# A change to a kernel

A Trainium2 kernel in raw Bass. Each change is traced through the code before it is run; then its result is given, and at the end why.

## The inputs

From the reference program:

~~~python
kernel_name = 'mk_flamingo_gated_d2_seqx_r8_112fb4'
~~~

The reference program's inputs, by name, type and shape:

~~~text
x: float32 [64, 64, 128]
ctx_1024: float32 [64, 64, 128]
g_xattn: float32 [2]
g_ffn: float32 [2]
L0_xattn_wq: float32 [128, 128]
L0_xattn_wk: float32 [128, 128]
L0_xattn_wv: float32 [128, 128]
L0_xattn_wo_w: float32 [128, 128]
L0_xattn_wo_b: float32 [128]
L0_ffn_gate_w: float32 [64, 128]
L0_ffn_gate_bias: float32 [64]
L0_ffn_Wg: float32 [64, 88, 128]
L0_ffn_Wu: float32 [64, 88, 128]
L0_ffn_Wd: float32 [64, 128, 88]
L0_ffn_Sg: float32 [176, 128]
L0_ffn_Su: float32 [176, 128]
L0_ffn_Sd: float32 [128, 176]
L1_xattn_W_q: float32 [128, 128]
L1_xattn_b_q: float32 [128]
L1_xattn_W_k: float32 [128, 128]
L1_xattn_b_k: float32 [128]
L1_xattn_W_v: float32 [128, 128]
L1_xattn_b_v: float32 [128]
L1_xattn_W_o: float32 [128, 128]
L1_xattn_b_o: float32 [128]
L1_ffn_Wg: float32 [128, 8]
L1_ffn_W1: float32 [8, 128, 512]
L1_ffn_b1: float32 [8, 512]
L1_ffn_W2: float32 [8, 512, 128]
L1_ffn_b2: float32 [8, 128]
~~~

## The kernel

This version passes the check below. Parts that the changes do not touch are left out, as marked.

~~~python
import numpy as np
from contextlib import ExitStack
import concourse.bass as bass
from concourse import mybir
ALU = mybir.AluOpType
ACT = mybir.ActivationFunctionType
AX = mybir.AxisListType
F32 = mybir.dt.float32
F32R = mybir.dt.float32r
BF16 = mybir.dt.bfloat16
P = 128
BATCH, SEQ, D = 64, 64, 128
TOK = BATCH * SEQ
HEADS, HD = 16, 8
EPS = 1e-5
MASKED = -1e30
GB = 4
GTOK = GB * SEQ
GROUPS = TOK // GTOK
LAGS = 8
STRIPS = 4
VW = 34
E0, I0, TOPK0, NG0, TOPG0 = 64, 88, 8, 8, 4
SHARED = 176
RSCALE = 2.5
# ... lines 26 to 29 left out
FTOK = 512
FGROUPS = TOK // FTOK
# ... lines 32 to 53 left out
def spread_rows(experts, rows, total):
    owner = np.arange(total) // rows
    one = (np.arange(experts)[:, None] == owner[None, :]).astype(np.float32)
    return np.concatenate([one, one])
def build(nc, A, out):
    x_dram = A["x"].rearrange("b s d -> (b s) d").rearrange("(t p) d -> p t d", p=P)
    out_dram = out.rearrange("b s d -> (b s) d").rearrange("(t p) d -> p t d", p=P)
    with ExitStack() as ctx:
        def sb(name, shape, dt=F32):
            return ctx.enter_context(nc.sbuf_tensor(name, shape, dt))
        def sem(name):
            return ctx.enter_context(nc.semaphore(name))
        bank = [ctx.enter_context(nc.psum_tensor(f"bank{i}", [P, 512], F32)) for i in range(8)]
        score = bank[0:4]
        w0, w1, w2, w3 = bank[4:8]
        x = sb("x", [P, TOK])
        xn2T = sb("xn2T", [P, TOK])
        rwT = sb("rwT", [P, TOK], F32R)
# ... lines 72 to 120 left out
        sc = sb("sc", [P, 2 * E0])
# ... lines 122 to 126 left out
        masked = sb("masked", [P, 2 * E0])
        top8 = sb("top8", [P, 2, 8])
        rest = sb("rest", [P, 2 * E0])
        wsel = sb("wsel", [P, 2 * E0])
        wsum = sb("wsum", [P, 2])
        rw = sb("rw", [P, 4 * E0])
        rwr = sb("rwr", [P, 2 * E0], F32R)
# ... lines 134 to 136 left out
        def layer_semaphores(L):
# ... lines 138 to 145 left out
            S = {name: sem(f"{name}{L}") for name in names}
# ... lines 147 to 151 left out
        block = ctx.enter_context(nc.Block())
        def first(value, n):
            return isinstance(value, int) and value == n
        held = {}
        def hold(eng, semaphore, value):
            eng.wait_ge(semaphore, value)
            if not isinstance(value, int):
                n = held.setdefault((eng.engine, semaphore.name), len(held))
                if eng.engine == mybir.EngineType.Pool:
                    eng.tensor_tensor(idle[:, n:n + 1], mhalf[:, 0:1], mhalf[:, 1:2], ALU.add)
                else:
                    eng.tensor_copy(idle[:, n:n + 1], cst[:, 0:1])
        def slots(eng, step):
            def has_group(j):
                return [0 <= j - lag < GROUPS for lag in range(LAGS)]
            for j in range(LAGS):
                step(j, j % 2, *has_group(j))
            with eng.Fori(0, (GROUPS - LAGS) // 2) as i:
                for h in range(2):
                    step(i * 2 + LAGS + h, h, *has_group(LAGS))
            for j in range(GROUPS, GROUPS + LAGS - 1):
                step(j, j % 2, *has_group(j))
        @block.sync
        def _(sp):
            sp.dma_start(cst[:], A["cst"]).then_inc(s_const, 16)
            S = layers[0]
            def small(L, S):
                pre = f"L{L}_"
                sp.dma_start(gates[:, 0:2], A["g_xattn"].rearrange("(a n) -> a n", a=1).to_broadcast([P, 2])).then_inc(S["weights"], 16)
                sp.dma_start(gates[:, 2:4], A["g_ffn"].rearrange("(a n) -> a n", a=1).to_broadcast([P, 2])).then_inc(S["weights"], 16)
                for n, s in enumerate(("q", "k")):
                    src = A[pre + "w" + s]
# ... lines 184 to 187 left out
                sp.dma_start(wr[:, 0:r.shape[1]], r).then_inc(S["weights"], 16)
                sp.dma_start(brow[:, 0, :], A[pre + "bo"].rearrange("(a n) -> a n", a=1).to_broadcast([P, P])).then_inc(S["weights"], 16)
                if L == 0:
                    sp.dma_start(brow[:, 1, 0:E0], A["L0_ffn_gate_bias"].rearrange("(a n) -> a n", a=1).to_broadcast([P, E0])).then_inc(S["weights"], 16)
                else:
                    sp.dma_start(brow[:, 1, :], A["L1_bv"].rearrange("(a n) -> a n", a=1).to_broadcast([P, P])).then_inc(S["weights"], 16)
                    sp.dma_start(bcol[:, 0:1], A["L1_bq"].rearrange("(n a) -> n a", a=1)).then_inc(S["weights"], 16)
                    sp.dma_start(bcol[:, 1:2], A["L1_bk"].rearrange("(n a) -> n a", a=1)).then_inc(S["weights"], 16)
# ... lines 196 to 207 left out
            sp.dma_start(wdn[:, 0:32 * P].rearrange("p (c d) -> p c d", d=P),
                         A["w2"].rearrange("(c p) d -> p c d", p=P)).then_inc(s_ffw, 16)
            sp.dma_start(b1[:], A["b1"]).then_inc(s_ffw, 16)
            for h in range(2):
# ... lines 212 to 215 left out
        N_SMALL = [9 * 16, 11 * 16]
        @block.tensor
        def _(pe):
            ident = cst[:, C_ID:C_ID + P]
            def attention(L):
                S = layers[L]
# ... lines 222 to 225 left out
                def step(j, par, n, f, m, v, b, c, r, k):
                    F, M, V, B, C, K = j - 1, j - 2, j - 3, j - 4, j - 5, j - 7
                    odd = 1 - par
                    def peeled(*js):
                        return isinstance(j, int) and j in js
                    def scores(u):
                        if u == 0:
                            pe.wait_ge(S["k_done"], M + 1)
                            pe.wait_ge(S["q_masked"], M + 1)
                        if not first(M, 0):
                            pe.wait_ge(S["probs"], M * 4 + (u - 3))
                        rows = slice(32 * u, 32 * u + 32)
                        for bb in range(GB):
                            for p in range(2):
                                c = (bb * 2 + p) * SEQ
                                mm = pe.matmul(score[u][:, c:c + SEQ], qm[rows, par, bb, 2 * p:2 * p + 2, :],
                                               kr[rows, par, bb * SEQ:(bb + 1) * SEQ],
                                               start=(bb == 0 and p == 0), stop=False, skip_group_check=True)
                        if L == 0:
                            mm = pe.matmul(score[u][:, :], idb[:], band[:].unsqueeze(1).to_broadcast([P, 8, 64]),
                                           start=False, stop=False, skip_group_check=True)
                        mm.then_inc(S["scores"], 1)
                    def shift(u):
                        pe.wait_ge(S["max_done"], M * 4 + (u + 1))
                        pe.matmul(score[u][:, :], idr[:], nmax[:, u, :].unsqueeze(2).to_broadcast([P, 8, 64]),
                                  start=False, stop=True, skip_group_check=True).then_inc(S["shifted"], 1)
                    def turn(u):
                        pe.wait_ge(S["probs"], V * 4 + (u + 1))
                        w = (w0, w3, w3, w3)[u]
                        if u == 0 and not (isinstance(j, int) and j - 2 >= GROUPS):
                            pe.wait_ge(S["k_read"], j - 1)
                        if u == 1 and k:
                            pe.wait_ge(S["rt_copied"], K + 1)
                        for bb in range(GB):
                            mm = pe.transpose(w[:, bb * P:(bb + 1) * P], work[:, u, bb * P:(bb + 1) * P], ident)
                        mm.then_inc(S["pt"], 1)
                    def values(u):
                        pe.wait_ge(S["pt_copied"], V * 4 + (u + 1))
                        w = w2
                        if u == 0:
                            pe.wait_ge(S["v_done" if L else "v_masked"], V + 1)
                        if not (u == 0 and first(V, 0)):
                            pe.wait_ge(S["o_done"], V * 4 + u)
                        for bb in range(GB):
                            mm = pe.matmul(w[:, bb * VW:(bb + 1) * VW], work2[:, u % 2, bb * P:(bb + 1) * P],
                                           vm[:, odd, bb, u, :], start=True, stop=True)
                        mm.then_inc(S["op"], 1)
                    def turn_x():
                        pe.wait_ge(S["xn"], F + 1)
                        if not v and not first(F, 0):
                            pe.wait_ge(S["k_read"], F)
                        for t in range(2):
                            mm = pe.transpose(w0[:, t * P:(t + 1) * P], xn[:, odd, t, :], ident)
                        mm.then_inc(S["xt"], 1)
                    def project(n, w, rhs, done):
                        for h in range(2 - L):
                            mm = pe.matmul(w[:, h * GTOK:(h + 1) * GTOK], wq[:, n, h * P:(h + 1) * P], rhs,
                                           start=True, stop=True)
                        mm.then_inc(done, 1)
                    def project_q():
                        pe.wait_ge(S["xt_copied"], F + 1)
                        project(0, w0, xnT[:, odd, :], S["qp"])
                    def project_k():
                        pe.wait_ge(S["ctx"][odd], (F - odd) * 16 + 32)
                        pe.wait_ge(S["q_read"], F + 1)
                        project(1, w0, ctxT[:, odd, :, 0, :], S["kp"])
                    def project_v():
                        if c:
                            pe.wait_ge(S["lg_read"], C + 1)
                        elif b:
                            pe.wait_ge(S["resid"], B + 1)
                        elif not first(F, 0):
                            pe.wait_ge(S["v_masked"], F)
                        for bb in range(GB):
                            mm = pe.matmul(w1[:, bb * P:(bb + 1) * P], ctxT[:, odd, bb, :, :], wv[:], start=True, stop=True)
                        mm.then_inc(S["vp"], 1)
                    def back_attn():
                        pe.wait_ge(S["o_done"], B * 4 + 4)
                        if peeled(GROUPS + 2, GROUPS + 3):
                            pe.wait_ge(S["lg_read"], C)
                        else:
                            pe.wait_ge(S["v_masked"], j - 1)
                        for bb in range(GB):
                            mm = pe.matmul(w1[:, bb * SEQ:(bb + 1) * SEQ], on[:, par, bb, :], cst[:, C_ID2:C_ID2 + 64],
                                           start=True, stop=True)
                        mm.then_inc(S["at"], 1)
                    def back_out():
                        pe.wait_ge(S["at_copied"], B + 1)
                        for t in range(2):
                            mm = pe.matmul(w1[:, t * P:(t + 1) * P], aT[:, t * P:(t + 1) * P], wo[:], start=True, stop=True)
                        mm.then_inc(S["y"], 1)
                    def back_turn():
                        pe.wait_ge(S["xn2"], C + 1)
                        if b:
                            pe.wait_ge(S["resid"], B + 1)
                        else:
                            pe.wait_ge(S["lg_read"], C)
                        for t in range(2):
                            mm = pe.transpose(w1[:, t * P:(t + 1) * P], xn2[:, t, :], ident)
                        mm.then_inc(S["x2t"], 1)
                    def back_logits():
                        pe.wait_ge(S["x2t_copied"], C + 1)
                        E = (E0, E1)[L]
                        for t in range(2):
                            mm = pe.matmul(w1[:, t * E:(t + 1) * E], ysb[:, t * P:(t + 1) * P], wr[:, 0:E], start=True, stop=True)
                        mm.then_inc(S["lg"], 1)
                    def back_weights():
                        E = (E0, E1)[L]
                        pe.wait_ge(S["route_v"], K + 1)
                        if not v:
                            pe.wait_ge(S["rt_copied"], K)
                        for t in range(2):
                            mm = pe.transpose(w3[0:2 * E, t * P:(t + 1) * P], rw[:, t * 2 * E:(t + 1) * 2 * E], ident)
                        mm.then_inc(S["rt"], 1)
                    if m: scores(0)
                    if k: back_weights()
                    if v: turn(0)
                    if b: back_attn()
                    if m: scores(1)
                    if v: values(0); turn(1)
                    if m: shift(0)
                    if b: back_out()
                    if f: turn_x()
                    if m: scores(2)
                    if v: values(1); turn(2)
                    if m: shift(1)
                    if f: project_q()
                    if c: back_turn()
                    if m: scores(3)
                    if v: values(2); turn(3)
                    if m: shift(2)
                    if f: project_k()
                    if c: back_logits()
                    if v: values(3)
                    if m: shift(3)
                    if f: project_v()
                slots(pe, step)
            def mixture(L):
                S = layers[L]
                chunks = (46, 32)[L]
                routed = (44, 32)[L]
                pe.wait_ge(s_ffw, (4 * 16, 9 * 16)[L])
                pe.wait_ge(s_sel, 16 * (L + 1))
                pe.wait_ge(S["x2_kept"], GROUPS)
                pe.wait_ge(S["rt_copied"], GROUPS)
                pe.wait_ge(S["x2t_copied"], GROUPS)
                pe.wait_ge(S["o_done"], GROUPS * 4)
                with pe.Fori(0, FGROUPS) as g:
                    k0 = g * chunks
                    toks = bass.ds(g * FTOK, FTOK)
                    def at(c):
                        return c * P if c <= routed else routed * P + (c - routed) * (SHARED // 2)
                    def down(c):
                        rows = SHARED // 2 if (L == 0 and c >= routed) else P
                        pe.wait_ge(S["hid"], k0 + (c + 1))
                        pe.matmul(bank[6][:, :], wdn[0:rows, c * P:(c + 1) * P], work2[0:rows, c % 3, :],
                                  start=(c == 0), stop=(c == chunks - 1 and L == 0), skip_group_check=True).then_inc(S["down"], 1)
                    for c in range(chunks):
                        rows = SHARED // 2 if (L == 0 and c >= routed) else P
                        if c >= 2:
                            pe.wait_ge(S["act"], k0 + (c - 1))
                            if L == 1:
                                pe.wait_ge(S["hid"], k0 + (c - 1))
                        pe.matmul(bank[c % 2][0:rows, :], wup[:, at(c):at(c) + rows], xn2T[:, toks],
                                  start=True, stop=True).then_inc(S["gate"], 1)
                        if L == 0:
                            if c >= 2:
                                pe.wait_ge(S["prod"], k0 + (c - 1))
                            pe.matmul(bank[2 + c % 2][0:rows, :], wup[:, ROWS0 + at(c):ROWS0 + at(c) + rows], xn2T[:, toks],
                                      start=True, stop=True).then_inc(S["up"], 1)
                        if c < routed:
                            if c >= 2 and L == 0:
                                pe.wait_ge(S["hid"], k0 + (c - 1))
                            lhsT = sel[:, c * P:(c + 1) * P] if L == 0 else sel1[:, (c // 4) * P:(c // 4 + 1) * P]
                            pe.matmul(bank[4 + c % 2][:, :], lhsT, rwT[0:lhsT.shape[0], toks],
                                      start=True, stop=True).then_inc(S["spread"], 1)
                        if c >= 2:
                            down(c - 2)
                    down(chunks - 2)
                    down(chunks - 1)
                    if L:
                        pe.matmul(bank[6][:, :], b2[:], rwT[0:2 * E1, toks].bitcast(F32), start=False, stop=True,
                                  skip_group_check=True).then_inc(S["down"], 1)
                    pe.wait_ge(S["y_copied"], g + 1)
                    for t in range(4):
                        mm = pe.transpose(bank[7][:, t * P:(t + 1) * P], ysb[:, t * P:(t + 1) * P], cst[:, C_ID:C_ID + P])
                    mm.then_inc(S["yt"], 1)
                    pe.wait_ge(S["x_done"], g + 1)
            for L in range(2):
# ... lines 415 to 417 left out
        def _(act):
            for L in range(2):
                S = layers[L]
                E = (E0, E1)[L]
# ... lines 422 to 424 left out
                def step(j, par, n, f, m, v, b, c, r, k):
                    F, M, V, B, C, K = j - 1, j - 2, j - 3, j - 4, j - 5, j - 7
                    odd = 1 - par
                    def load_context():
                        if not (first(j, 0) or first(j, 1)):
                            act.wait_ge(S["vp"], j - 1)
                        src = A["ctxT"][:, bass.ds(j * GTOK, GTOK)].rearrange("d (b s) -> d b s", s=SEQ)
                        for u in range(2):
                            act.dma_start(ctxT[:, par, :, u, :], src).then_inc(S["ctx"][par], 16)
                    def copy_turned(u):
                        act.wait_ge(S["pt"], V * 4 + (u + 1))
                        act.activation(work2[:, u % 2, :], (w0, w3, w3, w3)[u][:, :], ACT.Copy).then_inc(S["pt_copied"], 1)
                    def exps(u):
                        act.wait_ge(S["shifted"], M * 4 + (u + 1))
                        act.activation(work[:, u, :], score[u][:, :], ACT.Exp, scale=scale).then_inc(S["probs"], 1)
                    def keep_weights():
                        act.wait_ge(S["rt"], K + 1)
                        act.activation(rwT[0:2 * E, bass.ds(K * GTOK, GTOK)], w3[0:2 * E, 0:GTOK], ACT.Copy).then_inc(S["rt_copied"], 1)
                    def copy_attn():
                        act.wait_ge(S["at"], B + 1)
                        act.activation(aT[:], w1[:, 0:GTOK], ACT.Copy).then_inc(S["at_copied"], 1)
                    def copy_xn():
                        act.wait_ge(S["xt"], F + 1)
                        act.activation(xnT[:, odd, :], w0[:, 0:GTOK], ACT.Copy).then_inc(S["xt_copied"], 1)
                    def copy_xn2():
                        if isinstance(C, int) and C > 0:
                            act.wait_ge(S["x2_kept"], C)
                        act.wait_ge(S["x2t"], C + 1)
                        act.activation(ysb[:, 0:GTOK], w1[:, 0:GTOK], ACT.Copy).then_inc(S["x2t_copied"], 1)
                    def mask_queries():
                        if L == 0:
                            act.wait_ge(S["q_roped"], F + 1)
                        else:
                            act.wait_ge(S["qp"], F + 1)
                            if first(F, 0):
                                act.wait_ge(S["prep"], 1)
                        for h in range(4):
                            if L == 0:
                                a = act.activation(qm[:, odd, :, h, :], qr[:].rearrange("p (b s) -> p b s", s=SEQ), ACT.Copy,
                                                   scale=cst[:, C_HM + h:C_HM + h + 1])
                            else:
                                a = act.activation(qm[:, odd, :, h, :], w0[:, 0:GTOK].rearrange("p (b s) -> p b s", s=SEQ), ACT.Identity,
                                                   bias=bq4[:, h:h + 1], scale=cst[:, C_HM + h:C_HM + h + 1])
                        a.then_inc(S["q_masked"], 1)
                    def read_logits():
                        if L == 1 and not first(C, 0):
                            act.wait_ge(S["p2v"], C)
                        act.wait_ge(S["lg"], C + 1)
                        if L == 0:
                            act.activation(sg[:], w1[:, 0:2 * E0], ACT.Exp, scale=-1.0).then_inc(S["lg_read"], 1)
                        else:
                            act.activation(sg[:, 0:2 * E1], w1[:, 0:2 * E1], ACT.Copy).then_inc(S["lg_read"], 1)
                    def keep_xn2():
                        act.wait_ge(S["x2t_copied"], C + 1)
                        act.activation(xn2T[:, bass.ds(C * GTOK, GTOK)], ysb[:, 0:GTOK], ACT.Copy).then_inc(S["x2_kept"], 1)
                    if n: load_context()
                    if k: keep_weights()
                    if v: copy_turned(0)
                    if b: copy_attn()
                    if v: copy_turned(1)
                    if m: exps(0)
                    if f: copy_xn()
                    if v: copy_turned(2)
                    if m: exps(1)
                    if f and L == 1: mask_queries()
                    if c: copy_xn2()
                    if v: copy_turned(3)
                    if m: exps(2)
                    if c: read_logits(); keep_xn2()
                    if f and L == 0: mask_queries()
                    if m: exps(3)
                    if c and L == 1:
                        act.wait_ge(S["v2a"], C + 1)
                        act.activation(sc[:, 0:2 * E1], choice[:, 0:2 * E1], ACT.Exp).then_inc(S["a2v"], 1)
                slots(act, step)
                chunks = (46, 32)[L]
                routed = (44, 32)[L]
                with act.Fori(0, FGROUPS) as g:
                    for c in range(chunks):
                        rows = SHARED // 2 if (L == 0 and c >= routed) else P
                        act.wait_ge(S["gate"], g * chunks + (c + 1))
                        if c >= 2:
                            act.wait_ge(S["hid"] if L else S["prod"], g * chunks + (c - 1))
                        if L == 0:
                            act.activation(work[0:rows, c % 2, :], bank[c % 2][0:rows, :], ACT.Silu).then_inc(S["act"], 1)
                        else:
                            act.activation(work[:, c % 2, :], bank[c % 2][:, :], ACT.Gelu_apprx_tanh,
                                           bias=b1[:, c:c + 1]).then_inc(S["act"], 1)
                    act.wait_ge(S["down"], (g + 1) * (chunks + L))
                    act.activation(ysb[:], bank[6][:, :], ACT.Copy).then_inc(S["y_copied"], 1)
        @block.vector
        def _(dve):
# ... lines 517 to 521 left out
            dve.tensor_copy(vm[:, :, :, :, 32:34].rearrange("p a b s c -> p (a b s) c"),
                            cst[:, C_JM:C_JM + 2].unsqueeze(1).to_broadcast([P, 2 * GB * STRIPS, 2])).then_inc(s_ones, 1)
            for L in range(2):
                S = layers[L]
                E = (E0, E1)[L]
                dve.wait_ge(S["tanh"], 1)
                dve.tensor_scalar(gbo[:], brow[:, 0, :], gates[:, L:L + 1], None, ALU.mult)
                if L:
                    dve.tensor_tensor(bvm[:].rearrange("p (s c) -> p s c", c=32), brow[:, 1, :].rearrange("p (s c) -> p s c", c=32),
                                      cst[:, C_VM:C_VM + 32].unsqueeze(1).to_broadcast([P, 4, 32]), ALU.mult)
                dve.tensor_scalar(bq4[:], cst[:, C_HM:C_HM + 4], bcol[:, 0:1] if L else 0.0, None, ALU.mult).then_inc(S["prep"], 1)
                def step(j, par, n, f, m, v, b, c, r, k):
                    F, M, V, B, C, R = j - 1, j - 2, j - 3, j - 4, j - 5, j - 6
                    odd = 1 - par
                    def norm_stats():
                        for t in range(2):
                            a = dve.bn_stats(st[:, par, t, :], x[:, bass.ds(j * GTOK + t * P, P)])
                        a.then_inc(S["stats"], 1)
                        hold(dve, S["stats"], j + 1)
                        for t in range(2):
                            a = dve.bn_aggr(mv[:, par, t, :], st[:, par, t, :])
                        a.then_inc(S["varp"], 1)
                    def norm_apply():
                        dve.wait_ge(S["rstd"], j * 2 + 2)
                        for t in range(2):
                            a = dve.tensor_scalar(xn[:, par, t, :], x[:, bass.ds(j * GTOK + t * P, P)],
                                                  mv[:, par, t, 0:1], rs[:, par, t:t + 1], ALU.subtract, ALU.mult)
                        a.then_inc(S["xn"], 1)
                    def max_rows(u):
                        dve.wait_ge(S["scores"], M * 4 + (u + 1))
                        dve.tensor_reduce(nmax[:, u, :], score[u][:].rearrange("p (a k) -> p a k", k=SEQ), AX.X, ALU.max,
                                          negate=True).then_inc(S["max_done"], 1)
                    def outs(u):
                        w = w2
                        dve.wait_ge(S["op"], V * 4 + (u + 1))
                        o = w[:, 0:GB * VW].rearrange("p (b c) -> p b c", c=VW)
                        dve.reciprocal(rden[:, odd, :, :], o[:, :, 32:34]).then_inc(S["rden"], 1)
                        dve.wait_ge(S["rden"], V * 4 + (u + 1))
                        dve.tensor_tensor(rdm[:, odd, :, :, :], rden[:, odd, :, :].unsqueeze(3).to_broadcast([P, GB, 2, 2]),
                                          cst[:, C_JM:C_JM + 2].unsqueeze(1).unsqueeze(1).to_broadcast([P, GB, 2, 2]),
                                          ALU.mult).then_inc(S["rdm"], 1)
                        dve.wait_ge(S["rdm"], V * 4 + (u + 1))
                        dve.tensor_tensor(on[:, odd, :, 32 * u:32 * u + 32].rearrange("p b (h d) -> p b h d", d=HD),
                                          o[:, :, 0:32].rearrange("p b (h d) -> p b h d", d=HD),
                                          rdm[:, odd, :, :, :].rearrange("p b q r -> p b (q r)").unsqueeze(3).to_broadcast([P, GB, 4, HD]),
                                          ALU.mult).then_inc(S["o_done"], 1)
                    def rotate(n, w, ready, read):
                        dve.wait_ge(ready, F + 1)
                        if n == 0:
                            if not first(F, 0):
                                dve.wait_ge(S["q_roped"], F)
                        else:
                            if not first(F, 0):
                                dve.wait_ge(S["k_done"], F)
                        for h in range(2):
                            a = dve.tensor_tensor(rope[:, 2 * n + h, :].rearrange("p (b s) -> p b s", s=SEQ),
                                                  w[:, h * GTOK:(h + 1) * GTOK].rearrange("p (b s) -> p b s", s=SEQ),
                                                  cst[:, C_COS + 64 * h:C_COS + 64 * h + 64].unsqueeze(1).to_broadcast([P, GB, 64]),
                                                  ALU.mult)
                        a.then_inc(read, 1)
                    def mask_values():
                        dve.wait_ge(S["vp"], F + 1)
                        dve.tensor_tensor(vm[:, odd, :, :, 0:32],
                                          w1[:].rearrange("p (b s c) -> p b s c", b=GB, c=32),
                                          cst[:, C_VM:C_VM + 32].unsqueeze(1).unsqueeze(1).to_broadcast([P, GB, 4, 32]),
                                          ALU.mult).then_inc(S["v_masked"], 1)
                    def residual():
                        dve.wait_ge(S["y"], B + 1)
                        dve.wait_ge(S["xb"], B + 1)
                        xs = x[:, bass.ds(B * GTOK, GTOK)]
                        dve.scalar_tensor_tensor(xs, w1[:, 0:GTOK], gates[:, L:L + 1], xb[:, par, :], ALU.mult, ALU.add).then_inc(S["resid"], 1)
                        hold(dve, S["resid"], B + 1)
                        for t in range(2):
                            a = dve.bn_stats(st2[:, t, :], x[:, bass.ds(B * GTOK + t * P, P)])
                        a.then_inc(S["stats2"], 1)
                        hold(dve, S["stats2"], B + 1)
                        for t in range(2):
                            a = dve.bn_aggr(mv2[:, par, t, :], st2[:, t, :])
                        a.then_inc(S["varp2"], 1)
                    def norm2_apply():
                        dve.wait_ge(S["rstd2"], C * 2 + 2)
                        for t in range(2):
                            a = dve.tensor_scalar(xn2[:, t, :], x[:, bass.ds(C * GTOK + t * P, P)],
                                                  mv2[:, odd, t, 0:1], rs2[:, odd, t:t + 1], ALU.subtract, ALU.mult)
                        a.then_inc(S["xn2"], 1)
                    def route_scores():
                        dve.wait_ge(S["lg_read"], C + 1)
                        dve.tensor_scalar(sc[:], sg[:], 1.0, None, ALU.add).then_inc(S["v2a"], 1)
                        dve.wait_ge(S["v2a"], C * 3 + 1)
                        dve.reciprocal(sc[:], sc[:]).then_inc(S["v2a"], 1)
                        dve.wait_ge(S["v2a"], C * 3 + 2)
                        dve.tensor_tensor(choice[:].rearrange("p (t e) -> p t e", e=E0), sc[:].rearrange("p (t e) -> p t e", e=E0),
                                          brow[:, 1, 0:E0].unsqueeze(1).to_broadcast([P, 2, E0]), ALU.add).then_inc(S["v2a"], 1)
                        hold(dve, S["v2a"], C * 3 + 3)
                        for g in range(16):
                            a = dve.max(gtop[:, g, :], choice[:, g * 8:(g + 1) * 8])
                        a.then_inc(S["v2p"], 1)
                    def route_logits():
                        lg = sg[:, 0:2 * E1].rearrange("p (t e) -> p t e", e=E1)
                        dve.wait_ge(S["lg_read"], C + 1)
                        dve.tensor_reduce(top8[:, 0, 0:2], lg, AX.X, ALU.max).then_inc(S["v2p"], 1)
                        dve.wait_ge(S["v2p"], C + 1)
                        dve.tensor_tensor(choice[:, 0:2 * E1].rearrange("p (t e) -> p t e", e=E1), lg,
                                          top8[:, 0, 0:2].unsqueeze(2).to_broadcast([P, 2, E1]), ALU.subtract).then_inc(S["v2a"], 1)
                    def route_weights():
                        steps = (10, 5)[L]
                        n = [0]
                        def link(ins):
                            n[0] += 1
                            ins.then_inc(S["chain"], 1)
                            hold(dve, S["chain"], R * steps + n[0])
                        ws = wsel[:, 0:2 * E]
                        wt = ws.rearrange("p (t e) -> p t e", e=E)
                        parts = rw[:, 0:4 * E].rearrange("p (t a e) -> p t a e", t=2, a=2)
                        kept = rwr[:, 0:2 * E]
                        hold(dve, S["p2v"], R + 1)
                        if not first(R, 0):
                            hold(dve, S["rt"], R)
                        if L == 0:
                            for t in range(2):
                                ch = masked[:, t * E:(t + 1) * E]
                                link(dve.max(top8[:, t, :], ch))
                                link(dve.match_replace(rest[:, t * E:(t + 1) * E], top8[:, t, :], ch, MASKED))
                            link(dve.scalar_tensor_tensor(ws, rest[:], MASKED * 0.5, sc[:], ALU.is_lt, ALU.mult))
                        else:
                            dve.wait_ge(S["a2v"], R + 1)
                            link(dve.tensor_tensor(ws, sc[:, 0:2 * E], masked[:, 0:2 * E], ALU.mult))
                        link(dve.tensor_reduce(wsum[:], wt, AX.X, ALU.add))
                        if L == 0:
                            link(dve.tensor_scalar(wsum[:], wsum[:], 1e-20, None, ALU.add))
                        link(dve.reciprocal(wsum[:], wsum[:]))
                        link(dve.scalar_tensor_tensor(wt, wt, (RSCALE, 1.0)[L], wsum[:].unsqueeze(2).to_broadcast([P, 2, E]),
                                                      ALU.mult, ALU.mult))
                        link(dve.tensor_copy(kept, ws))
                        dve.tensor_copy(parts[:, :, 0, :], kept.bitcast(F32).rearrange("p (t e) -> p t e", e=E))
                        dve.tensor_tensor(parts[:, :, 1, :], wt, kept.bitcast(F32).rearrange("p (t e) -> p t e", e=E),
                                          ALU.subtract).then_inc(S["route_v"], 1)
                        assert n[0] == steps, n[0]
                    def bias_keys():
                        dve.wait_ge(S["kp"], F + 1)
                        dve.tensor_scalar(kr[:, odd, :], w0[:, 0:GTOK], bcol[:, 1:2], None, ALU.add).then_inc(S["k_done"], 1)
                    if c: norm2_apply()
                    if m: max_rows(0)
                    if n: norm_stats()
                    if m: max_rows(1)
                    if v: outs(0)
                    if b: residual()
                    if m: max_rows(2)
                    if v: outs(1)
                    if f and L == 0: rotate(0, w0, S["qp"], S["q_read"])
                    if m: max_rows(3)
                    if v: outs(2)
                    if f and L == 0: rotate(1, w0, S["kp"], S["k_read"])
                    if f and L == 1: bias_keys()
                    if v: outs(3)
                    if f: mask_values()
                    if n: norm_apply()
                    if r: route_weights()
                    if c and L == 0: route_scores()
                    if c and L == 1: route_logits()
                slots(dve, step)
                chunks = (46, 32)[L]
                routed = (44, 32)[L]
                dve.wait_ge(S["pt_copied"], GROUPS * 4)
                with dve.Fori(0, FGROUPS) as g:
                    k0 = g * chunks
                    def weigh(c):
                        if L == 0:
                            dve.wait_ge(S["prod"], k0 + (c + 1))
                        else:
                            dve.wait_ge(S["act"], k0 + (c + 1))
                        dve.wait_ge(S["spread"], g * routed + (c + 1))
                        if c >= 3:
                            dve.wait_ge(S["down"], g * (chunks + L) + (c - 2))
                        src = work[:, 2 + c % 2, :] if L == 0 else work[:, c % 2, :]
                        dve.tensor_tensor(work2[:, c % 3, :], src, bank[4 + c % 2][:, :], ALU.mult).then_inc(S["hid"], 1)
                    for c in range(chunks):
                        if L == 0:
# ... lines 700 to 702 left out
                            dve.tensor_tensor(work[0:rows, 2 + c % 2, :], work[0:rows, c % 2, :], bank[2 + c % 2][0:rows, :],
                                              ALU.mult).then_inc(S["prod"], 1)
                            if c >= routed:
                                dve.wait_ge(S["prod"], k0 + (c + 1))
# ... lines 707 to 711 left out
                    xs = x[:, bass.ds(g * FTOK, FTOK)]
                    dve.scalar_tensor_tensor(xs, bank[7][:, :], gates[:, 2 + L:3 + L], xs, ALU.mult, ALU.add).then_inc(S["x_done"], 1)
                dve.wait_ge(S["x_done"], FGROUPS)
        @block.gpsimd
        def _(pool):
# ... lines 717 to 719 left out
            for L in range(2):
                S = layers[L]
# ... lines 722 to 724 left out
                def step(j, par, n, f, m, v, b, c, r, k):
                    F, V, B, R = j - 1, j - 3, j - 4, j - 6
                    odd = 1 - par
                    def add_bias():
                        if not (first(V, 0) or first(V, 1)):
                            pool.wait_ge(S["resid"], V - 1)
                        pool.tensor_tensor(xb[:, odd, :].rearrange("p (t d) -> p t d", d=P),
                                           x[:, bass.ds(V * GTOK, GTOK)].rearrange("p (t d) -> p t d", d=P),
                                           gbo[:].unsqueeze(1).to_broadcast([P, 2, P]), ALU.add).then_inc(S["xb"], 1)
                    def deviation(varp, rstd, group, var, plus, inverse):
                        hold(pool, varp, group + 1)
                        pool.tensor_scalar(plus, var, EPS, None, ALU.add).then_inc(rstd, 1)
                        pool.wait_ge(rstd, group * 2 + 1)
                        pool.tensor_tensor(inverse, plus, mhalf[:], ALU.pow).then_inc(rstd, 1)
                    def rope_queries():
                        pool.wait_ge(S["q_read"], F + 1)
                        if not first(F, 0):
                            pool.wait_ge(S["q_masked"], F)
                        pool.tensor_tensor(qr[:], rope[:, 0, :], rope[:, 1, :], ALU.add).then_inc(S["q_roped"], 1)
                    def rope_keys():
                        pool.wait_ge(S["k_read"], F + 1)
                        pool.tensor_tensor(kr[:, odd, :], rope[:, 2, :], rope[:, 3, :], ALU.add).then_inc(S["k_done"], 1)
                    def bias_values():
                        pool.wait_ge(S["v_masked"], F + 1)
                        vals = vm[:, odd, :, :, 0:32]
                        pool.tensor_tensor(vals, vals, bvm[:].rearrange("p (s c) -> p s c", c=32).unsqueeze(1).to_broadcast([P, GB, 4, 32]),
                                           ALU.add).then_inc(S["v_done"], 1)
                    if r and L == 0:
                        pool.wait_ge(S["v2p"], R + 1)
# ... lines 754 to 761 left out
                    if f and L == 1: bias_values()
                def ranks(link, val):
                    for t in range(2):
                        vj = val[:, t * 8:t * 8 + 8].unsqueeze(1).to_broadcast([P, 8, 8])
# ... lines 766 to 779 left out
                def route0(B):
                    n = [0]
                    def link(ins):
                        n[0] += 1
                        ins.then_inc(S["route_p"], 1)
                        hold(pool, S["route_p"], B * 14 + n[0])
                    link(pool.tensor_tensor(gsum[:], gtop[:, :, 0], gtop[:, :, 1], ALU.add))
# ... lines 787 to 790 left out
                    pool.tensor_tensor(masked[:].rearrange("p (g e) -> p g e", e=8), choice[:].rearrange("p (g e) -> p g e", e=8),
                                       rank[:].unsqueeze(2).to_broadcast([P, 16, 8]), ALU.mult).then_inc(S["p2v"], 1)
                    assert n[0] == 14, n[0]
                def route1(B):
                    n = [0]
                    def link(ins):
                        n[0] += 1
                        ins.then_inc(S["route_p"], 1)
                        hold(pool, S["route_p"], B * 12 + n[0])
                    ranks(link, sg)
                    if not first(B, 0):
                        hold(pool, S["route_v"], B)
                    pool.tensor_scalar(masked[:, 0:16], rank[:], 2.0, None, ALU.is_lt).then_inc(S["p2v"], 1)
                    assert n[0] == 12, n[0]
                slots(pool, step)
def kernel(**inputs):
    import concourse.bacc as _bacc
    from concourse.bass_utils import run_bass_kernel_spmd as _run
    I = {k: np.asarray(v) for k, v in inputs.items()}
# ... lines 810 to 832 left out
    for name, v in a.items():
        v = np.ascontiguousarray(v)
        arrays[f"in_{name}"] = v
        args[name] = nc.dram_tensor(f"in_{name}", v.shape, mybir.dt.from_np(v.dtype), kind="ExternalInput").ap()
    out = nc.dram_tensor("out_0", (BATCH, SEQ, D), F32, kind="ExternalOutput").ap()
# ... lines 838 to 841 left out
~~~

## The check

Each version is built for the chip and then run in the instruction-level simulator with its race detector on. The run must end, and the outputs must be finite and agree with the reference within bounds. A version can fail by a data race, a semaphore race, a deadlock, NaN or inf, wrong values, a read of memory that it has not written, or a refusal by the build. The simulator fills memory that was never written with NaN and refuses most reads of bytes that still belong to an earlier tile. The race detector takes semaphore waits and drains, with what follows from them, as order. Queue order serves between TensorE's matmuls and transposes, except in the row-tile case below; on another engine it does not order a compute instruction's write after an earlier compute instruction's read, whatever the distance. It also counts as data races, when nothing orders them, two engines on one PSUM bank and 32-partition quadrant, reads included; two matmuls from different row tiles of one tiling mode into one bank and quadrant; and two Pool instructions in which different Q7 cores both read or both write the same 16 partitions, the cores being counted from each operand's start partition. A wait on an engine's compute instruction covers its earlier compute instructions. Most reads of SBUF or PSUM bytes last written under another tensor's name are refused, padding included.

## Change 1, to the kernel above

~~~diff
--- before.py
+++ after.py
@@ -252,10 +252,10 @@
                     def turn(u):
                         pe.wait_ge(S["probs"], V * 4 + (u + 1))
                         w = (w0, w3, w3, w3)[u]
-                        if u == 0 and not (isinstance(j, int) and j - 2 >= GROUPS):
+                        if u == 0 and not (isinstance(j, int) and j < 8):
+                            pe.wait_ge(S["rt_copied"], K)
+                        elif u == 0:
                             pe.wait_ge(S["k_read"], j - 1)
-                        if u == 1 and k:
-                            pe.wait_ge(S["rt_copied"], K + 1)
                         for bb in range(GB):
                             mm = pe.transpose(w[:, bb * P:(bb + 1) * P], work[:, u, bb * P:(bb + 1) * P], ident)
                         mm.then_inc(S["pt"], 1)
@@ -332,13 +332,14 @@
                     def back_weights():
                         E = (E0, E1)[L]
                         pe.wait_ge(S["route_v"], K + 1)
-                        if not v:
+                        if f:
+                            pe.wait_ge(S["k_read"], F + 1)
+                        elif not v:
                             pe.wait_ge(S["rt_copied"], K)
                         for t in range(2):
-                            mm = pe.transpose(w3[0:2 * E, t * P:(t + 1) * P], rw[:, t * 2 * E:(t + 1) * 2 * E], ident)
+                            mm = pe.transpose(w0[0:2 * E, t * P:(t + 1) * P], rw[:, t * 2 * E:(t + 1) * 2 * E], ident)
                         mm.then_inc(S["rt"], 1)
                     if m: scores(0)
-                    if k: back_weights()
                     if v: turn(0)
                     if b: back_attn()
                     if m: scores(1)
@@ -359,6 +360,7 @@
                     if v: values(3)
                     if m: shift(3)
                     if f: project_v()
+                    if k: back_weights()
                 slots(pe, step)
             def mixture(L):
                 S = layers[L]
@@ -439,7 +441,7 @@
                         act.activation(work[:, u, :], score[u][:, :], ACT.Exp, scale=scale).then_inc(S["probs"], 1)
                     def keep_weights():
                         act.wait_ge(S["rt"], K + 1)
-                        act.activation(rwT[0:2 * E, bass.ds(K * GTOK, GTOK)], w3[0:2 * E, 0:GTOK], ACT.Copy).then_inc(S["rt_copied"], 1)
+                        act.activation(rwT[0:2 * E, bass.ds(K * GTOK, GTOK)], w0[0:2 * E, 0:GTOK], ACT.Copy).then_inc(S["rt_copied"], 1)
                     def copy_attn():
                         act.wait_ge(S["at"], B + 1)
                         act.activation(aT[:], w1[:, 0:GTOK], ACT.Copy).then_inc(S["at_copied"], 1)
@@ -478,7 +480,6 @@
                         act.wait_ge(S["x2t_copied"], C + 1)
                         act.activation(xn2T[:, bass.ds(C * GTOK, GTOK)], ysb[:, 0:GTOK], ACT.Copy).then_inc(S["x2_kept"], 1)
                     if n: load_context()
-                    if k: keep_weights()
                     if v: copy_turned(0)
                     if b: copy_attn()
                     if v: copy_turned(1)
@@ -493,6 +494,7 @@
                     if c: read_logits(); keep_xn2()
                     if f and L == 0: mask_queries()
                     if m: exps(3)
+                    if k: keep_weights()
                     if c and L == 1:
                         act.wait_ge(S["v2a"], C + 1)
                         act.activation(sc[:, 0:2 * E1], choice[:, 0:2 * E1], ACT.Exp).then_inc(S["a2v"], 1)
@@ -604,59 +606,74 @@
                             a = dve.tensor_scalar(xn2[:, t, :], x[:, bass.ds(C * GTOK + t * P, P)],
                                                   mv2[:, odd, t, 0:1], rs2[:, odd, t:t + 1], ALU.subtract, ALU.mult)
                         a.then_inc(S["xn2"], 1)
-                    def route_scores():
+                    def score_one():
                         dve.wait_ge(S["lg_read"], C + 1)
                         dve.tensor_scalar(sc[:], sg[:], 1.0, None, ALU.add).then_inc(S["v2a"], 1)
+                    def score_two():
                         dve.wait_ge(S["v2a"], C * 3 + 1)
                         dve.reciprocal(sc[:], sc[:]).then_inc(S["v2a"], 1)
+                    def score_three():
                         dve.wait_ge(S["v2a"], C * 3 + 2)
                         dve.tensor_tensor(choice[:].rearrange("p (t e) -> p t e", e=E0), sc[:].rearrange("p (t e) -> p t e", e=E0),
                                           brow[:, 1, 0:E0].unsqueeze(1).to_broadcast([P, 2, E0]), ALU.add).then_inc(S["v2a"], 1)
+                    def score_four():
                         hold(dve, S["v2a"], C * 3 + 3)
                         for g in range(16):
                             a = dve.max(gtop[:, g, :], choice[:, g * 8:(g + 1) * 8])
                         a.then_inc(S["v2p"], 1)
-                    def route_logits():
+                    def score_logits():
                         lg = sg[:, 0:2 * E1].rearrange("p (t e) -> p t e", e=E1)
                         dve.wait_ge(S["lg_read"], C + 1)
                         dve.tensor_reduce(top8[:, 0, 0:2], lg, AX.X, ALU.max).then_inc(S["v2p"], 1)
                         dve.wait_ge(S["v2p"], C + 1)
                         dve.tensor_tensor(choice[:, 0:2 * E1].rearrange("p (t e) -> p t e", e=E1), lg,
                                           top8[:, 0, 0:2].unsqueeze(2).to_broadcast([P, 2, E1]), ALU.subtract).then_inc(S["v2a"], 1)
-                    def route_weights():
-                        steps = (10, 5)[L]
-                        n = [0]
-                        def link(ins):
-                            n[0] += 1
-                            ins.then_inc(S["chain"], 1)
-                            hold(dve, S["chain"], R * steps + n[0])
-                        ws = wsel[:, 0:2 * E]
-                        wt = ws.rearrange("p (t e) -> p t e", e=E)
+                    ws = wsel[:, 0:2 * E]
+                    wt = ws.rearrange("p (t e) -> p t e", e=E)
+                    kept = rwr[:, 0:2 * E]
+                    links = (8, 5)[L]
+                    def pick_one():
+                        hold(dve, S["p2v"], R + 1)
+                        for t in range(2):
+                            a = dve.max(top8[:, t, :], masked[:, t * E:(t + 1) * E])
+                        a.then_inc(S["chain"], 1)
+                    def pick_two():
+                        hold(dve, S["chain"], R * links + 1)
+                        for t in range(2):
+                            a = dve.match_replace(rest[:, t * E:(t + 1) * E], top8[:, t, :], masked[:, t * E:(t + 1) * E], MASKED)
+                        a.then_inc(S["chain"], 1)
+                    def pick_three():
+                        dve.wait_ge(S["chain"], R * links + 2)
+                        dve.scalar_tensor_tensor(ws, rest[:], MASKED * 0.5, sc[:], ALU.is_lt, ALU.mult).then_inc(S["chain"], 1)
+                    def pick_best_two():
+                        dve.wait_ge(S["a2v"], R + 1)
+                        dve.wait_ge(S["p2v"], R + 1)
+                        dve.tensor_tensor(ws, sc[:, 0:2 * E], masked[:, 0:2 * E], ALU.mult).then_inc(S["chain"], 1)
+                    def weigh_one():
+                        dve.wait_ge(S["chain"], R * links + links - 4 - (L == 0))
+                        dve.tensor_reduce(wsum[:], wt, AX.X, ALU.add).then_inc(S["chain"], 1)
+                    def weigh_two():
+                        if L == 0:
+                            dve.wait_ge(S["chain"], R * links + links - 4)
+                            dve.tensor_scalar(wsum[:], wsum[:], 1e-20, None, ALU.add).then_inc(S["chain"], 1)
+                    def weigh_three():
+                        dve.wait_ge(S["chain"], R * links + links - 3)
+                        dve.reciprocal(wsum[:], wsum[:]).then_inc(S["chain"], 1)
+                    def weigh_four():
+                        hold(dve, S["chain"], R * links + links - 2)
+                        dve.scalar_tensor_tensor(wt, wt, (RSCALE, 1.0)[L], wsum[:].unsqueeze(2).to_broadcast([P, 2, E]),
+                                                 ALU.mult, ALU.mult).then_inc(S["chain"], 1)
+                    def weigh_five():
+                        dve.wait_ge(S["chain"], R * links + links - 1)
+                        dve.tensor_copy(kept, ws).then_inc(S["chain"], 1)
+                    def weigh_six():
                         parts = rw[:, 0:4 * E].rearrange("p (t a e) -> p t a e", t=2, a=2)
-                        kept = rwr[:, 0:2 * E]
-                        hold(dve, S["p2v"], R + 1)
+                        dve.wait_ge(S["chain"], R * links + links)
                         if not first(R, 0):
-                            hold(dve, S["rt"], R)
-                        if L == 0:
-                            for t in range(2):
-                                ch = masked[:, t * E:(t + 1) * E]
-                                link(dve.max(top8[:, t, :], ch))
-                                link(dve.match_replace(rest[:, t * E:(t + 1) * E], top8[:, t, :], ch, MASKED))
-                            link(dve.scalar_tensor_tensor(ws, rest[:], MASKED * 0.5, sc[:], ALU.is_lt, ALU.mult))
-                        else:
-                            dve.wait_ge(S["a2v"], R + 1)
-                            link(dve.tensor_tensor(ws, sc[:, 0:2 * E], masked[:, 0:2 * E], ALU.mult))
-                        link(dve.tensor_reduce(wsum[:], wt, AX.X, ALU.add))
-                        if L == 0:
-                            link(dve.tensor_scalar(wsum[:], wsum[:], 1e-20, None, ALU.add))
-                        link(dve.reciprocal(wsum[:], wsum[:]))
-                        link(dve.scalar_tensor_tensor(wt, wt, (RSCALE, 1.0)[L], wsum[:].unsqueeze(2).to_broadcast([P, 2, E]),
-                                                      ALU.mult, ALU.mult))
-                        link(dve.tensor_copy(kept, ws))
+                            dve.wait_ge(S["rt"], R)
                         dve.tensor_copy(parts[:, :, 0, :], kept.bitcast(F32).rearrange("p (t e) -> p t e", e=E))
                         dve.tensor_tensor(parts[:, :, 1, :], wt, kept.bitcast(F32).rearrange("p (t e) -> p t e", e=E),
                                           ALU.subtract).then_inc(S["route_v"], 1)
-                        assert n[0] == steps, n[0]
                     def bias_keys():
                         dve.wait_ge(S["kp"], F + 1)
                         dve.tensor_scalar(kr[:, odd, :], w0[:, 0:GTOK], bcol[:, 1:2], None, ALU.add).then_inc(S["k_done"], 1)
@@ -668,17 +685,29 @@
                     if b: residual()
                     if m: max_rows(2)
                     if v: outs(1)
+                    if r and L == 0: pick_one()
                     if f and L == 0: rotate(0, w0, S["qp"], S["q_read"])
+                    if r and L == 0: pick_two()
                     if m: max_rows(3)
+                    if r and L == 0: pick_three()
+                    if r and L == 1: pick_best_two()
                     if v: outs(2)
+                    if r: weigh_one()
                     if f and L == 0: rotate(1, w0, S["kp"], S["k_read"])
                     if f and L == 1: bias_keys()
+                    if r: weigh_two()
+                    if c and L == 0: score_one()
+                    if c and L == 1: score_logits()
+                    if r: weigh_three()
                     if v: outs(3)
+                    if r: weigh_four()
+                    if c and L == 0: score_two()
+                    if r: weigh_five()
                     if f: mask_values()
+                    if r: weigh_six()
+                    if c and L == 0: score_three()
                     if n: norm_apply()
-                    if r: route_weights()
-                    if c and L == 0: route_scores()
-                    if c and L == 1: route_logits()
+                    if c and L == 0: score_four()
                 slots(dve, step)
                 chunks = (46, 32)[L]
                 routed = (44, 32)[L]
~~~

### Trace

1. Hunks in order.
- `turn`: for u=0 and j≥8 the wait is `rt_copied` ≥ K; for j<8 it stays `k_read` ≥ j-1. The u=1 wait on `rt_copied` goes.
- `back_weights`: waits `k_read` ≥ F+1 if f, `rt_copied` ≥ K if neither f nor v; output moves from w3 (bank 7) to w0 (bank 4); the call moves to the end of the PE step.
- `keep_weights`: reads w0 and moves behind `exps(3)`.
- DVE: `route_scores` and `route_weights` are split into pieces, with `chain` counted by `links` = 8 or 5 (was 10 or 5), and `route_logits` becomes `score_logits`. The `rt` wait moves into `weigh_six`; `sc`, `choice`, `top8`, `rest`, `wsel`, `wsum`, `rwr`, `rw` are touched.
- The pieces are interleaved with `outs`, `rotate`, `mask_values` and `norm_apply`.

2. Trips. GROUPS = 4096/256 = 16. Steps run 0..7 static, 8..15 in the loop, 16..22 static. f is 1..16, v 3..18, c 5..20, r 6..21, k 7..22.

3. Is w0 free when `back_weights` writes? At j=7, f holds, so it waits `k_read` ≥ 7, the DVE read of group 6's key projection. ACT's `copy_xn` read precedes through `xt_copied` in `project_q`. In a middle trip j=10 it waits 10, again this step's key read. At j=17 f is false and v true: no added wait, but the last w0 writer is `turn(0)`, whose ACT reader is covered by `values(0)` with `pt_copied` ≥ V*4+1, earlier on PE. Step 16's weights were covered by `turn(0)` at 17: `rt_copied` ≥ 10, K at step 16 being 9. At j=19 `elif not v` waits `rt_copied` ≥ 12, reached by step 18. Closed.

4. Is w0 free for `turn(0)`? At j=7 it waits `k_read` ≥ 6, step 6's read, and no weights exist yet. At j=8 it waits `rt_copied` ≥ 1, from step 7. The key read of step 7 is covered because step 7's `back_weights` waited on it before its transposes. At j=18 it waits 11, reached by step 17. `turn_x` follows `values(0)` whenever v holds, so ACT's read of w0 is over. Bank 4 has no open collision.

5. w3 lost its `rt_copied` wait. Its writers in the attention are now only `turn(1..3)`. `turn(1)` in the next step follows `values(3)`, which waited `pt_copied` ≥ V*4+4; within a step `values(1)` and `values(2)` do the same. Closed.

6. In layer 1 no printed line increments `k_read`; `bias_keys` increments `k_done`. `turn_x` in layer 1 also waits `S["k_read"]`, so the dictionary must supply it, in omitted lines of `layer_semaphores`. The deciding line is left out; no fault is established.

7. Chain counts. Layer 0: picks 1, 2, 3, then `weigh_one` 4, two 5, three 6, four 7, five 8. The waits are 8-4-1=3, 4, 5, 6, 7, 8: each names the preceding producer. Layer 1: pick 1, weigh 2, 3, 4, 5, with waits 5-4-0=1, 2, 3, 4, 5. Each of the `for t` pairs increments on its second instruction, which covers the first. Values at R=3, layer 0: base 24, `weigh_one` waits 27. Correct.

8. Does `score_one` destroy `sc` before `pick_three` reads it? Layer 0: `pick_three` reads group R, `score_one` writes group R+1 later in the same step. DVE queue order alone would not do. `weigh_one` waits the increment of `pick_three`, and stands between them. Closed. `score_three` overwrites `choice`: Pool's read ended before `p2v` ≥ R+1, held by `pick_one`; the earlier `dve.max` reads precede `v2p`, on which Pool waits. `gtop` closes the same way.

9. The early `hold(dve, S["rt"], R)` is gone; what protects `wsel`, `rwr` and `rw`? `rw` is written only in `weigh_six` behind `rt` ≥ R. `wsel` and `rwr` were read by the previous `weigh_six`, so `route_v` ≥ R must be known. Layer 1: `route1` holds `route_v` ≥ B before `p2v`, and `pick_best_two` waits `p2v`. Layer 0: for `wsel`, step j's `pick_three` follows `rotate(0)` when f; its `qp` comes from PE after `xn`, incremented by the previous step's `norm_apply`, behind `weigh_six`. For j≥17, `xn2`'s wait does not come before `pick_three` by that road; the protection is `p2v`, whose `route0` must wait for DVE's reads of `masked`, in omitted lines. The change moves none of those omitted lines. No printed contradiction.

10. The remaining scratch. `rest` is rewritten after the wait on 3, `top8` after the wait on 2, `wsum` after `weigh_five` waited for `weigh_four`. In layer 1 `top8` and `choice` are rewritten after `a2v` ≥ R+1, which ACT gives after `v2a` ≥ R+1 and after reading `choice`. ACT writes `sc` for C after `v2a` ≥ C+1; that DVE instruction is behind `pick_best_two`. Closed.

11. Deadlock: `weigh_six` at j waits `rt` ≥ j-6, now made at the end of PE step j. At j=7 it is `rt` ≥ 1, K=0. PE ahead of it needs `max_done`, `o_done` up to `outs(2)`, `q_read`, `k_read` ≥ 7 and `lg_read`; `rotate(1)` and `outs` all precede `weigh_six` on DVE. `outs(3)` and `mask_values` need `values(3)` and `project_v`, both ahead of `back_weights`. The latter's `route_v` ≥ 1 came from DVE step 6. No cycle.

12. `score_one` waits `lg_read` before `outs(3)`. `back_logits` needs `values(2)` (`o_done` of `outs(1)`), `project_k` and ACT's `copy_xn2`; `read_logits` follows `exps(2)`, needing `shift(2)`. None needs `outs(3)`. ACT `keep_weights` stands after `exps(3)`, and `shift(3)` precedes `back_weights`. Layer 1's `a2v` waits `keep_weights` of the same step, still before DVE's next `pick_best_two`.

13. `pick_one` waits `p2v` before `rotate(0)`. If Pool ran `route0` behind `rope_queries`, this would be a cycle. Printed: the Pool step opens with `pool.wait_ge(S["v2p"], R + 1)`; the call itself is omitted. A wait placed there suggests routing goes first. In layer 1 Pool's printed need of a late DVE result is `bias_values`, last in the step. Left open, weakly.

14. Waits on loop values: `max` and `match_replace` still use `hold`; the plain ones stand before `tensor_reduce`, `reciprocal`, `tensor_scalar`, `scalar_tensor_tensor`, `tensor_tensor` and `tensor_copy`. Each hold column is rewritten only after a later increment. The mixture still waits `rt_copied` ≥ 16 before using bank 4. Operands and shapes are legal: a 128-row fp32 transpose into a quarter bank each.

15. Weighing: the riskiest new access is the w0 write of `back_weights`, closed by `k_read` ≥ F+1 and by `turn(0)`'s `rt_copied` ≥ K. The residual risk is Pool's hidden order. The forecast is a pass.

Verdict before the run: it passes the check (chance of passing: 83 in 100).

### Result

The version passed the check.

## Why change 1 passed

A near version failed with a data race:

~~~text
PsumBankConflict: PSUM bank conflict (core 0): DVE READ(bank6) and the earlier PE WRITE(bank6) both use PSUM bank 6, partitions 0-31, and nothing orders them: the earlier instruction is PE instruction #475 and engine DVE is only synchronized with PE instructions through #466.
Prior Instruction I-736 :  PE Matmult out=[dt.float32@bank6_set+384:[[512, 128], [1, 128]]] in=[dt.float32@cst_set:[[486, 128], [1, 128]], dt.float32@rw_set+128:[[256, 128], [1, 128]]] start_tensor_calc=True stop_tensor_calc=True is_transpose=True tile_size=(128, 128) tile_position=(0, 0)  update:S[rt0]++1
[cut]
~~~

From that version to this one (the hunks that bear on the fault; 2 others are left out):

~~~diff
--- before.py
+++ after.py
@@ -253,5 +253,7 @@
                         pe.wait_ge(S["probs"], V * 4 + (u + 1))
                         w = (w0, w3, w3, w3)[u]
-                        if u == 0 and not (isinstance(j, int) and j - 2 >= GROUPS):
+                        if u == 0 and not (isinstance(j, int) and j < 8):
+                            pe.wait_ge(S["rt_copied"], K)
+                        elif u == 0:
                             pe.wait_ge(S["k_read"], j - 1)
                         for bb in range(GB):
@@ -331,8 +333,10 @@
                         E = (E0, E1)[L]
                         pe.wait_ge(S["route_v"], K + 1)
-                        if not first(K, 0):
+                        if f:
+                            pe.wait_ge(S["k_read"], F + 1)
+                        elif not v:
                             pe.wait_ge(S["rt_copied"], K)
                         for t in range(2):
-                            mm = pe.transpose(w2[0:2 * E, GTOK + t * P:GTOK + (t + 1) * P], rw[:, t * 2 * E:(t + 1) * 2 * E], ident)
+                            mm = pe.transpose(w0[0:2 * E, t * P:(t + 1) * P], rw[:, t * 2 * E:(t + 1) * 2 * E], ident)
                         mm.then_inc(S["rt"], 1)
                     if m: scores(0)
@@ -348,5 +352,4 @@
                     if m: shift(1)
                     if f: project_q()
-                    if k: back_weights()
                     if c: back_turn()
                     if m: scores(3)
@@ -358,4 +361,5 @@
                     if m: shift(3)
                     if f: project_v()
+                    if k: back_weights()
                 slots(pe, step)
             def mixture(L):
@@ -438,5 +442,5 @@
                     def keep_weights():
                         act.wait_ge(S["rt"], K + 1)
-                        act.activation(rwT[0:2 * E, bass.ds(K * GTOK, GTOK)], w2[0:2 * E, GTOK:2 * GTOK], ACT.Copy).then_inc(S["rt_copied"], 1)
+                        act.activation(rwT[0:2 * E, bass.ds(K * GTOK, GTOK)], w0[0:2 * E, 0:GTOK], ACT.Copy).then_inc(S["rt_copied"], 1)
                     def copy_attn():
                         act.wait_ge(S["at"], B + 1)
~~~

The risk is the new home of the router-weight transpose. In the near version `back_weights` wrote `w2`, bank 6, at `GTOK + t * P`. Element 384 in the message is 256 + 128, so t = 1. It ran between `project_q` and `back_turn`, after `values(1)` had filled columns 0 to 135 of the same bank. DVE reads those columns in `outs`, likely `outs(1)` here, and its wait on `op` reached PE only through #466, while the transpose was #475. Disjoint columns did not help: the check counts bank and quadrant, and the Trainium skill's PSUM page says the same.

The passing version leaves `w2` to `values` and `outs`. In `w0`, the DVE key read comes first by `pe.wait_ge(S["k_read"], F + 1)`, and ACT's `copy_xn` read by the `xt_copied` wait in `project_q`. Once f ends, `values(0)` has waited on `pt_copied` for `turn(0)`'s reader. `turn(0)` waits `rt_copied` ≥ K before it overwrites the weights, and `elif not v` does this in the tail. At j=8 the dropped `k_read` wait is carried by step 7's `back_weights`, which waited for 7. How layer 1 meets `k_read` rests on lines left out.

On a chip. No chip run of this version is shown, and a pass in the simulator leaves that open.

The trace in hindsight. The forecast was right. Steps 3 and 4 decided it; their values (7, 10, 12; 1, 11) recount correctly. Step 9 is incomplete: "For j≥17 ... the protection is `p2v`". In layer 0 `pick_two` and `pick_three` wait for `chain` increments that DVE makes in the same step, behind the previous `weigh_six`. A wait on an engine's compute instruction covers its earlier compute instructions, so these waits protect `wsel` and `rwr` at every step, 17 to 21 included. In layer 0 `masked` is covered by Pool's printed wait `v2p` ≥ R+1. Step 6 rested on the left-out semaphore dictionary, steps 9 and 13 on left-out Pool lines. The pass settles in the simulator that layer 1 meets `k_read`, that Pool's order makes no cycle, and that `masked` and the scratch buffers do not race. The trace did not compare the choice of `w0` with a bank that `outs` reads.

To carry over. When a transpose moves to another PSUM bank or another place in the issue order, list every other engine that reads or writes that bank, at any column, and find the wait, or the drain with what follows from it, on each side: before the new write for the old reads and writes, and before the next writer for the new reader.
